# A change to a kernel

A Trainium2 kernel in raw Bass. Each change is traced through the code before it is run; then its result is given, and at the end why.

## The inputs

From the reference program:

~~~python
kernel_name = 'mk_metaformer_d1_conv_nchw512_r4_dc0041'
~~~

The reference program's inputs, by name, type and shape:

~~~text
x: float32 [16, 128, 28, 28]
L0_conv_dw_w: float32 [128, 1, 3, 3]
L0_conv_dw_b: float32 [128]
L0_conv_bn1_g: float32 [128]
L0_conv_bn1_b: float32 [128]
L0_conv_bn1_m: float32 [128]
L0_conv_bn1_v: float32 [128]
L0_conv_pw_w: float32 [128, 128, 1, 1]
L0_conv_pw_b: float32 [128]
L0_conv_bn2_g: float32 [128]
L0_conv_bn2_b: float32 [128]
L0_conv_bn2_m: float32 [128]
L0_conv_bn2_v: float32 [128]
L0_ffn_Wr: float32 [128, 8]
L0_ffn_W1: float32 [8, 128, 512]
L0_ffn_b1: float32 [8, 512]
L0_ffn_W2: float32 [8, 512, 128]
L0_ffn_b2: float32 [8, 128]
~~~

## The kernel

This version passes the check below. Parts that the changes do not touch are left out, as marked.

~~~python
from contextlib import ExitStack
import concourse.bass as bass
from concourse import mybir
ALU = mybir.AluOpType
ACT = mybir.ActivationFunctionType
AX_X = mybir.AxisListType.X
F32 = mybir.dt.float32
F16 = mybir.dt.float16
I32 = mybir.dt.int32
U32 = mybir.dt.uint32
ds = bass.ds
B, C, H, W = 16, 128, 28, 28
HW = H * W
P = 112
TPI = HW // P
TILES = B * TPI
N = B * HW
E, F, CAP = 8, 512, 1024
SB = CAP // 128
FT = F // 128
ROW = C + E + 2
INV, SHIFT = C + E, C + E + 1
HALF = HW // 2
LINES = H // 2
PW = W + 2
HS = CAP // 2
HC = C // 2
LOWER = (LINES + 2) * PW
DW_THRESH, PW_THRESH = 4.0, 0.001
BN_EPS, LN_C_EPS, LN_T_EPS = 1e-5, 1e-6, 1e-5
BANK_TILES = (range(4), range(4, TPI))
PE_TAPS = 6
TAPS = [(dy, dx) for dy in range(3) for dx in range(3)]
DVE_TAPS = len(TAPS) - PE_TAPS
LOOP_FIRST, LOOP_END, LAST_PAIR = 4, B // 2 - 1, B // 2 + 1
LAST, LAST_BUT_ONE = B - 1, B - 2
ROUNDS = 16
OFFSET = HW / 2
LIMIT = float(CAP - B * OFFSET)
UNROLL = 5
BUFS = 4
ENDS = 4
FIRST_OF_SUMS = (0, 2, 5)
FOLDS_BEHIND = {3: range(0, 4), 4: range(4, 10), 5: range(10, B)}
FOLDS_AT_LAST = (range(0, 1), range(1, 3), range(3, B))
STORES_AMONG_BLOCKS = 1
LAST_TILES = (TPI - 1) * B
HALVES = ((0, 4), (4, 8))
FIRST_PIECES = ((0, 1), (1, 4), (4, 8))
def pieces(e):
    return FIRST_PIECES if e == 0 else HALVES
def pieces_before(e):
    return sum(len(pieces(k)) for k in range(e))
def found(e, half):
    return pieces_before(e) + len(pieces(e)) - 1 + half
def slot_steps(e):
    return e * 6 + pieces_before(e)
def steps(eng, step):
    for pair in range(LOOP_FIRST):
        for u in range(2):
            step(pair, u)
    with eng.Fori(LOOP_FIRST, LOOP_END) as pair:
        for u in range(2):
            step(pair, u)
    for pair in range(LOOP_END, LAST_PAIR):
        for u in range(2):
            step(pair, u)
    step(LAST_PAIR, 0)
def image(pair, u, lag):
    o = u - lag
    img, use = pair * 2 + o, pair + o // 2
    active = not isinstance(pair, int) or 0 <= img < B
    return active, img, o % 2, use
def since(number, first):
    return not isinstance(number, int) or number >= first
def build(nc, x, dw_w, dw_b, bn1_g, bn1_b, bn1_m, bn1_v, pw_w, pw_b, bn2_g, bn2_b, bn2_m, bn2_v,
          Wr, W1, b1, W2, b2, out):
    x_d = x.rearrange("b c h w -> c b (h w)")
    out_d = out.rearrange("b c h w -> c b (h w)")
    w1_d = W1.rearrange("e d f -> d e f")
    w2_d = W2.rearrange("e (t p) d -> p e t d", p=128)
    with ExitStack() as ctx:
        def sb(name, shape, dt=F32):
            return ctx.enter_context(nc.sbuf_tensor(name, shape, dt))
        def sem(name):
            return ctx.enter_context(nc.semaphore(name))
        def pair_of(name):
            return [sem(f"{name}{q}") for q in range(2)]
        rows_dram = nc.dram_tensor("token_rows", (N, ROW), F32).ap()
        y_dram = nc.dram_tensor("moe_sum", (N, C), F32).ap()
        mid_dram = nc.dram_tensor("moe_sum_mid", (N, C), F32).ap()
        late_dram = nc.dram_tensor("moe_sum_late", (N, C), F32).ap()
        mid_t = mid_dram.rearrange("(i p t) c -> p i t c", p=P, t=TPI)
        late_t = late_dram.rearrange("(i p t) c -> p i t c", p=P, t=TPI)
        rows_t = rows_dram.rearrange("(i p t) c -> p i t c", p=P, t=TPI)
        y_t = y_dram.rearrange("(i p t) c -> p i t c", p=P, t=TPI)
        psA, psB, psC, psD = (ctx.enter_context(nc.psum_tensor(f"ps{n}", [128, 2, 512], F32)) for n in "ABCD")
        ident = sb("ident", [128, 128])
        ones = sb("ones", [128, 128])
        avg = sb("avg", [128, 128])
        before = sb("before", [P, P], F16)
        same_expert = sb("same_expert", [128, 128])
        mod_i = sb("mod_i", [128, 128], I32)
        tile_row = sb("tile_row", [P, P])
        part_i = sb("part_i", [P, 3], I32)
        tile_col = sb("tile_col", [P, 1])
        slot_row = sb("slot_row", [P, CAP], F16)
        slot_col = sb("slot_col", [128, SB])
        round_bits = sb("round_bits", [128, 4], I32)
        eps_c = sb("eps_c", [128, 1])
        eps_t = sb("eps_t", [128, 1])
        warm = sb("warm", [128, 2])
        prm = sb("prm", [128, 10])
        fold = sb("fold", [128, 12])
        taps_w = sb("taps_w", [128, 9])
        taps_turned = sb("taps_turned", [128, 9])
        ident_half = sb("ident_half", [128, HC])
        tap_diag = sb("tap_diag", [128, PE_TAPS, HC])
        tap_turned = sb("tap_turned", [128, PE_TAPS, HC])
        pw_raw = sb("pw_raw", [128, 128])
        pw_T = sb("pw_T", [128, 128])
        pw_masked = sb("pw_masked", [128, 2, 128])
        wr_raw = sb("wr_raw", [128, E])
        wr_c = sb("wr_c", [128, E])
        b1_raw = sb("b1_raw", [E * FT, 128])
        b1_T = sb("b1_T", [128, E * FT])
        b2_rows = sb("b2_rows", [128, E, C])
        x_in = sb("x_in", [128, 2, HW])
        x_res = sb("x_res", [128, 2, HW])
        x_pad = sb("x_pad", [128, 2, (H + 2) * PW])
        ln_tok = sb("ln_tok", [P, 2, TPI * C])
        st = sb("st", [P, 2 * TPI, 6])
        sm = sb("sm", [P, 7, 2 * TPI])
        ln_sm, row_sm = sm[:, :, 0:TPI], sm[:, :, TPI:2 * TPI]
        work = sb("work", [128, 8 * HW])
        conv, act1, act2, x1 = (work[:, 2 * HW * n:2 * HW * (n + 1)].rearrange("c (q n) -> c q n", q=2) for n in range(4))
        limits = sb("limits", [128, 2])
        keep1 = sb("keep1", [128, 2])
        keep2 = sb("keep2", [128, 2])
        x1_all = sb("x1_all", [128, N])
        rows = sb("rows", [P, 2, TPI * ROW])
        logits = sb("logits", [P, TILES * E])
        dist = sb("dist", [128, HW])
        junk = work[:, 0:2 * HW].bitcast(mybir.dt.bfloat16).rearrange("c (k n) -> c k n", n=HW)
# ... lines 145 to 215 left out
        s_ma, s_mb, s_mom, s_inv, s_sc = (sem(n) for n in ("sums_ready", "squares_ready", "moments", "inverses", "scales"))
        s_t2, s_pad, s_conv, s_taken, s_tap, s_h1, s_sg1, s_kp1, s_wm = (sem(n) for n in (
            "ln_channels", "padded", "conv_sums", "conv_taken", "taps_added", "act1_ready", "act1_signs", "keep1_ready", "pw_masked_ready"))
        s_pw, s_h2, s_sg2, s_kp2, s_x1 = (sem(n) for n in (
            "pw_sums", "act2_ready", "act2_signs", "keep2_ready", "x1_ready"))
        s_x1c = pair_of("x1_kept")
        s_xtu = pair_of("lower_half_turned")
        s_t3, s_m3, s_std3, s_n3, s_rl = (sem(n) for n in (
            "row_tokens", "row_stats", "row_std", "rows_taken", "row_logits"))
        s_rows = pair_of("rows_stored")
        s_yz, s_lz = sem("y_zeroed"), sem("late_y_zeroed")
        s_yin = [sem(f"sums_loaded{k}") for k in range(B)]
        s_fd, s_fk = sem("sums_turned"), sem("sums_added")
        s_sp, s_sd, s_se, s_cand, s_cnt, s_tot, s_rnd = (sem(n) for n in (
            "search_turned", "search_math", "exps_summed", "candidates", "counted", "totals", "rounds"))
        s_ltt, s_ltc = sem("logits_turned"), sem("logits_T_ready")
        s_dist, s_tie1, s_pm, s_own, s_g, s_idx = (sem(n) for n in (
            "slot_distances", "ties_before", "slot_math", "tile_ranks_ready", "slot_ranks", "slots_found"))
        s_gat = [[sem(f"rows_gathered_h{h}_{k}") for k in range(BUFS)] for h in range(2)]
        s_sca = pair_of("rows_scattered")
        s_w1, s_w2 = pair_of("w1_loaded"), pair_of("w2_loaded")
        s_pt, s_ptc, s_l1, s_gelu, s_l2, s_yb, s_yr = (sem(n) for n in (
            "picked_turned", "picked_T_ready", "hidden_sums", "hidden_ready", "out_sums", "out_biased", "out_rows"))
        s_b2 = sem("b2_loaded")
        s_ge, s_gt = sem("gate_exp"), sem("gate_ready")
        s_fo = [sem(f"out_stored{k}") for k in range(ENDS)]
        s_ft, s_fa = sem("final_turned"), sem("final_added")
        s_tapn, s_sdi, s_pd, s_odd, s_sgn = (sem(n) for n in (
            "inner_taps", "search_inner", "slot_count", "odd_dist_ready", "signs_summed"))
        s_bits, s_nest, s_fit, s_end = (sem(n) for n in ("next_bits", "nested_ready", "fitting_ready", "search_end"))
        s_pool, s_act, s_pe = sem("pool_past_waits"), sem("act_past_waits"), sem("pe_past_waits")
        s_pn = sem("picked_normed")
        s_need, s_landed = sem("blocks_needed"), sem("last_blocks_landed")
        s_blk = [sem(f"last_block_scattered{b}") for b in range(SB)]
        s_lg, s_lx = sem("last_logits"), sem("last_rows_turned")
        ctx.enter_context(nc.allow_low_precision(reason="a partition's counts are whole numbers up to HW: fp16 holds them exactly"))
        block = ctx.enter_context(nc.Block())
        @block.sync
        def _(sp):
            def load_x(img, q):
                sp.dma_start(x_in[:, q:q + 1, :], x_d[:, ds(img, 1), :]).then_inc(s_xin[q], 16)
            load_x(0, 0)
            for n, src in enumerate((bn1_g, bn1_b, bn1_m, bn1_v, bn2_g, bn2_b, bn2_m, bn2_v, dw_b, pw_b)):
                sp.dma_start(prm[:, n:n + 1], src.rearrange("(c a) -> c a", a=1)).then_inc(s_prm, 16)
            taps_d = dw_w.rearrange("c a h w -> c (a h w)")
            sp.dma_start(taps_w[:, :], taps_d).then_inc(s_prm, 16)
            sp.dma_start(taps_turned[0:HC, :], taps_d[HC:C, :]).then_inc(s_prm, 16)
            sp.dma_start(taps_turned[HC:C, :], taps_d[0:HC, :]).then_inc(s_prm, 16)
            load_x(1, 1)
            def store_rows(img, q):
                sp.wait_ge(s_rl, img + 1)
                sp.dma_start(rows_t[:, ds(img, 1), :, :].rearrange("p i t c -> p (i t) c"),
                             rows[:, q, :].rearrange("p (t c) -> p t c", c=ROW)).then_inc(s_rows[q], 16)
            def step(pair, u):
                on, img, q, use = image(pair, u, 6)
                if on:
                    store_rows(img, q)
                on, img, q, use = image(pair, u, 1)
                if on:
                    sp.wait_ge(s_pad, img * 2 + 2)
                    for to, of in ((0, HC), (HC, 0)):
                        sp.dma_start(x_turned[to:to + HC, q, :], x_pad[of:of + HC, q, LINES * PW:LINES * PW + LOWER])\
                            .then_inc(s_xtu[q], 16)
                on, img, q, use = image(pair, u, -2)
                if on and since(img, 2):
                    sp.wait_ge(s_t1, img * 2 - 2)
                    load_x(img, q)
                on, img, q, use = image(pair, u, 3)
                if on:
                    sp.wait_ge(s_x1, img + 1)
                    sp.dma_start(x1_all[:, ds(img * HW, HW)], x1[:, q, :]).then_inc(s_x1c[q], 16)
                on, img, q, use = image(pair, u, 1)
                if on:
                    if since(img, 2):
                        sp.wait_ge(s_x1, img - 1)
                    sp.dma_start(x_res[:, q:q + 1, :], x_d[:, ds(img, 1), :]).then_inc(s_xres[q], 16)
                    if isinstance(img, int) and img == 0:
                        sp.wait_ge(s_const, 1)
                    sp.dma_start(y_t[:, ds(img, 1), :, :].rearrange("p i t c -> p (i t) c"),
                                 zero_rows.rearrange("p (t c) -> p t c", c=C)).then_inc(s_yz, 16)
            steps(sp, step)
            for img in range(B - 3, B):
                store_rows(img, img % 2)
            def load_w(e, q):
                sp.dma_start(w1[:, q:q + 1, :], w1_d[:, ds(e, 1), :]).then_inc(s_w1[q], 16)
                sp.dma_start(w2[:, q, :].rearrange("p (t d) -> p t d", d=C),
                             w2_d[:, ds(e, 1), :, :].rearrange("p e t d -> p (e t) d")).then_inc(s_w2[q], 16)
            load_w(0, 0)
            sp.dma_start(b2_rows[:, :, :], b2.rearrange("(a e) d -> a e d", a=1).to_broadcast([128, E, C])).then_inc(s_b2, 16)
            load_w(1, 1)
            for img in range(B):
                sp.dma_start(mid_t[:, ds(img, 1), :, :].rearrange("p i t c -> p (i t) c"),
                             zero_rows.rearrange("p (t c) -> p t c", c=C)).then_inc(s_lz, 16)
            for img in range(B):
                sp.dma_start(late_t[:, ds(img, 1), :, :].rearrange("p i t c -> p (i t) c"),
                             zero_rows.rearrange("p (t c) -> p t c", c=C)).then_inc(s_lz, 16)
            def load_sums(of, img):
                sp.dma_start(sums_in[img].rearrange("p (t c) -> p t c", c=C),
                             of[:, ds(img, 1), :, :].rearrange("p i t c -> p (i t) c")).then_inc(s_yin[img], 16)
            for e in range(2, E):
                if e == 5:
                    sp.wait_ge(s_sca[0], 16 * SB)
                    sp.wait_ge(s_sca[1], 16 * SB)
                    for q in range(2):
                        sp.wait_ge(s_rows[q], 16 * B // 2)
                        sp.wait_ge(s_x1c[q], 16 * B // 2)
                    for img in range(B - 2):
                        load_sums(y_t, img)
                sp.wait_ge(s_l2, (e - 1) * 2)
                load_w(e, e % 2)
                if e == 6:
                    sp.wait_ge(s_idx, pieces_before(E))
                    for img in range(B - 2, B):
                        load_sums(y_t, img)
            sp.wait_ge(s_sca[0], 3 * 16 * SB)
            sp.wait_ge(s_sca[1], 2 * 16 * SB)
            for img in range(B):
                sp.wait_ge(s_fd, 2 * img + 2)
                load_sums(mid_t, img)
            sp.wait_ge(s_sca[0], 4 * 16 * SB)
            sp.wait_ge(s_sca[1], 3 * 16 * SB)
            sp.wait_ge(s_need, 2)
            def load_late(img):
                sp.wait_ge(s_fd, 2 * (B + img) + 2)
                at = LAST_TILES + img
                sp.wait_ge(s_landed, sp.value_load(need[at:at + 1, 0:1], min_val=1, max_val=SB))
                load_sums(late_t, img)
            for img in range(B):
                load_late(img)
            sp.wait_ge(s_landed, SB)
            for k in range(ENDS):
                sp.wait_ge(s_fo[k], 16 * B // ENDS)
            for q in range(2):
                sp.wait_ge(s_rows[q], 16 * B // 2)
        @block.gpsimd
        def _(pool):
            nc.gpsimd.memset(ident[:, :], 0.0)
            nc.gpsimd.memset(eps_c[:, :], LN_C_EPS)
            nc.gpsimd.memset(eps_t[:, :], LN_T_EPS).then_inc(s_cz, 1)
            pool.wait_ge(s_cz, 1)
            nc.gpsimd.affine_select(out=ident[:, :], in_=ident[:, :], compare_op=ALU.not_equal, fill=1.0,
                                    base=0, pattern=[[-1, 128]], channel_multiplier=1).then_inc(s_ident, 1)
            nc.gpsimd.memset(avg[:, :], 1.0 / C).then_inc(s_avg, 1)
            nc.gpsimd.memset(ones[:, :], 1.0)
            nc.gpsimd.memset(limits[:, 0:1], -DW_THRESH)
            nc.gpsimd.memset(limits[:, 1:2], -PW_THRESH)
            nc.gpsimd.memset(cnt[:, 0:3], -OFFSET)
            nc.gpsimd.memset(cnt[:, 3:4], 0.0)
            nc.gpsimd.memset(sign_sum[:, :], 0.0)
            nc.gpsimd.memset(x_pad[:, :, :], 0.0)
            nc.gpsimd.memset(zero_rows, 0.0)
            nc.gpsimd.iota(tile_row[:, :], pattern=[[1, TPI], [TPI, B]], base=0, channel_multiplier=0,
                           allow_small_or_imprecise_dtypes=True)
            nc.gpsimd.iota(part_i[:, 0:1], pattern=[[0, 1]], base=0, channel_multiplier=1)
            nc.gpsimd.iota(mod_i[:, :], pattern=[[-1, 128]], base=128, channel_multiplier=1)
            nc.gpsimd.iota(round_bits[:, :], pattern=[[1, 4]], base=0, channel_multiplier=0)
            nc.gpsimd.iota(slot_row[:, :], pattern=[[1, CAP]], base=0, channel_multiplier=0,
                           allow_small_or_imprecise_dtypes=True)
            nc.gpsimd.iota(slot_col[:, :], pattern=[[128, SB]], base=0, channel_multiplier=1,
                           allow_small_or_imprecise_dtypes=True).then_inc(s_const, 1)
            def gather(e, half):
                k = e % BUFS
                if e >= BUFS and half == 0:
                    pool.wait_ge(s_pt, (e - BUFS) * 2 + 2)
                    pool.wait_ge(s_ge, e - BUFS + 1)
                pool.wait_ge(s_idx, pieces_before(e) + 1 if e == 0 and half == 0 else found(e, half))
                pool.sem_inc(s_pool, 1)
                for b in range(4 * half, 4 * half + 4):
                    if (e, b) == (0, 1):
                        pool.wait_ge(s_idx, found(e, half))
                    nc.gpsimd.indirect_dma_start(
                        out=picked_in[k][:, b, :], out_offset=None, in_=rows_dram,
                        in_offset=bass.IndirectOffsetOnAxis(ap=slot_idx[:, e, b:b + 1], axis=0),
                    ).then_inc(s_gat[half][k], 16)
            def scatter(e):
                q = e % 2
                if e not in FIRST_OF_SUMS:
                    pool.wait_ge(s_sca[1 - q], (e + 1) // 2 * (16 * SB))
                elif e > 0:
                    pool.wait_ge(s_lz, 2 * 16 * B)
                if e in (3, 6):
                    pool.wait_ge(s_sca[q], e // 2 * (16 * SB))
                sums = (y_dram, mid_dram, late_dram)[sum(e >= first for first in FIRST_OF_SUMS[1:])]
                for b in range(SB):
                    if b % 4 == 0:
                        pool.wait_ge(s_yr, e * 2 + (b // 4 + 1))
                        pool.sem_inc(s_pool, 1)
                    at = bass.IndirectOffsetOnAxis(ap=slot_idx[:, e, b:b + 1], axis=0)
                    if e == E - 1:
                        nc.gpsimd.indirect_dma_start(out=sums, out_offset=at, in_=y_rows[:, q, b, :],
                                                     in_offset=None, compute_op=ALU.add).then_inc(s_blk[b], 16)
                    elif e in FIRST_OF_SUMS:
                        nc.gpsimd.indirect_dma_start(out=sums, out_offset=at, in_=y_rows[:, q, b, :],
                                                     in_offset=None).then_inc(s_sca[q], 16)
                    else:
                        nc.gpsimd.indirect_dma_start(out=sums, out_offset=at, in_=y_rows[:, q, b, :],
                                                     in_offset=None, compute_op=ALU.add).then_inc(s_sca[q], 16)
            pool.wait_ge(s_ltc, 3)
            by_expert = logits_T[:, :].rearrange("p (e k) -> p e k", e=E)
            nc.gpsimd.tensor_tensor(by_expert, top[0:P, :].unsqueeze(2).to_broadcast([P, E, P]), by_expert, ALU.subtract)\
                .then_inc(s_dist, 1)
            for q in range(2):
                pool.wait_ge(s_rows[q], 16 * B // 2)
            pool.wait_ge(s_yz, 16 * B)
            for e in range(3):
                gather(e, 0)
                gather(e, 1)
            scatter(0)
            for e in (3, 4):
                gather(e, 0)
                gather(e, 1)
            scatter(1)
            gather(5, 0)
            gather(5, 1)
            scatter(2)
            gather(6, 0)
            gather(6, 1)
            scatter(3)
            gather(7, 0)
            scatter(4)
            scatter(5)
            gather(7, 1)
            scatter(6)
            scatter(7)
        @block.scalar
        def _(act):
            act.dma_start(pw_raw[:, :], pw_w.rearrange("o c h w -> o (c h w)")).then_inc(s_w, 16)
            act.dma_start(wr_raw[:, :], Wr).then_inc(s_w, 16)
            act.dma_start(b1_raw[:, :], b1.rearrange("e (t f) -> (e t) f", f=128)).then_inc(s_w, 16)
            act.wait_ge(s_cz, 1)
            nc.scalar.activation(warm[:, 0:1], eps_c[:, :], ACT.Sqrt)
            def copy_rows(img, q, use, logits_of=row_logits):
                if since(img, 2):
                    act.wait_ge(s_rows[q], use * 16)
                for a, tiles in enumerate(BANK_TILES):
                    act.wait_ge(s_t3, img * 2 + a + 1)
                    nc.scalar.activation(rows_v[:, q, tiles.start:tiles.stop, 0:C], row_tiles[:, tiles.start:tiles.stop, :], ACT.Copy)
                nc.scalar.activation(rows_v[:, q, :, C:C + E], logits_of, ACT.Copy).then_inc(s_n3, 1)
            def step(pair, u):
                k = pair * 2 + u
                on1, img1, q1, _ = image(pair, u, 1)
                on2, img2, q2, _ = image(pair, u, 2)
                on3, img3, q3, _ = image(pair, u, 3)
                on5, img5, q5, use5 = image(pair, u, 5)
                on6, img6, _, _ = image(pair, u, 6)
                if on1 or on6:
                    act.wait_ge(s_mom, k)
                if on1:
                    nc.scalar.activation(ln_sm[:, 4, :], ln_sm[:, 3, :], ACT.Sqrt, bias=eps_c[0:P, :],
                                         scale=1.0 / C).then_inc(s_std1, 1)
                if on6:
                    nc.scalar.activation(row_sm[:, 4, :], row_sm[:, 3, :], ACT.Sqrt, bias=eps_t[0:P, :],
                                         scale=1.0 / C).then_inc(s_std3, 1)
                if isinstance(img1, int) and img1 == 0:
                    act.wait_ge(s_bnv, 1)
                    nc.scalar.activation(fold[:, 2:4], fold[:, 0:2], ACT.Sqrt).then_inc(s_bns, 1)
                if on3:
                    if since(img3, 1):
                        act.wait_ge(s_kp1, img3)
                        act.wait_ge(s_sg2, img3)
                    act.wait_ge(s_h1, img3 + 1)
                    nc.scalar.activation(signs[:, :], act1[:, q3, :], ACT.Sign, bias=limits[:, 0:1],
                                         accum_out=keep1[:, 0:1]).then_inc(s_sg1, 1)
                if on5:
                    copy_rows(img5, q5, use5)
                if on1:
                    act.wait_ge(s_sc, k)
                    if since(img1, 2):
                        act.wait_ge(s_t2, img1 * 2 - 2)
                    for tiles in BANK_TILES:
                        for t in tiles:
                            ins = nc.scalar.activation(ln_tok[:, q1, t * C:(t + 1) * C], ln_tiles[:, t, :], ACT.Identity,
                                                       bias=ln_sm[:, 6, t:t + 1], scale=ln_sm[:, 5, t:t + 1])
                        ins.then_inc(s_n1, 1)
                if isinstance(img1, int) and img1 == 0:
                    act.wait_ge(s_wps, 1)
                    nc.scalar.activation(pw_T[:, :], psD[:, 0, 0:128], ACT.Copy)
                    nc.scalar.activation(b1_T[:, :], psD[:, 0, 128:128 + E * FT], ACT.Copy).then_inc(s_wsb, 1)
                if on1:
                    if isinstance(img1, int) and img1 == 0:
                        act.wait_ge(s_const, 1)
# ... lines 497 to 534 left out
            def count_signs(r, last=False):
                act.wait_ge(s_cand, r + 1)
                for column, lo in ((3, 0),) if last else ((3, 0), (2, HALF)):
                    value = 0 if last else column
                    ins = nc.scalar.activation(signs[:, lo:HW] if column == 3 else signs2[:, :], odd_dist[:, lo:HW].bitcast(F32),
                                               ACT.Sign, bias=cand[:, value:value + 1].bitcast(F32), scale=-1.0,
                                               accum_out=sign_sum[:, column:column + 1])
                ins.then_inc(s_sgn, 1)
            def take_logits(a):
                act.wait_ge(s_ltt, a + 1)
                nc.scalar.activation(logits_T[:, a * 4 * P:(a + 1) * 4 * P], psD[0:P, a, 0:4 * P],
                                     ACT.Copy).then_inc(s_ltc, 1)
# ... lines 547 to 563 left out
            def take_turned(e, h):
                act.wait_ge(s_pt, e * 2 + h + 1)
                nc.scalar.activation(picked_T[:, h * HS:(h + 1) * HS], psA[:, h, :], ACT.Copy).then_inc(s_ptc, 1)
            def gate_exps(e):
                for h in range(2):
                    act.wait_ge(s_gat[h][e % BUFS], e // BUFS * (8 * SB) + 8 * SB)
                if since(e, 1):
                    act.wait_ge(s_gt, e)
                act.sem_inc(s_act, 1)
                nc.scalar.activation(gate_e[:, :], picked_in[e % BUFS][:, :, C + e:C + e + 1].rearrange("s b a -> s (b a)"),
                                     ACT.Exp, bias=neg_max[:, ds(e, 1)]).then_inc(s_ge, 1)
            def last_gate_exps(h):
                e = E - 1
                act.wait_ge(s_gat[h][e % BUFS], e // BUFS * (8 * SB) + 8 * SB)
                if h == 0:
                    act.wait_ge(s_gt, e)
                act.sem_inc(s_act, 1)
                nc.scalar.activation(gate_e[:, 4 * h:4 * h + 4],
                                     picked_in[e % BUFS][:, 4 * h:4 * h + 4, C + e:C + e + 1].rearrange("s b a -> s (b a)"),
                                     ACT.Exp, bias=neg_max[:, ds(e, 1)]).then_inc(s_ge, 1)
            def load_gelu(k=0):
                nc.scalar.activation(warm[:, k:k + 1], eps_c[:, :], ACT.Gelu)
            def gelus(e, h, some=range(FT)):
                for f in some:
                    act.wait_ge(s_l1, e * (2 * FT) + (h * FT + f + 1))
                    act.sem_inc(s_act, 1)
                    nc.scalar.activation(hid[:, f, h * HS:(h + 1) * HS], hidden_bank[f], ACT.Gelu,
                                         bias=b1_T[:, ds(e * FT + f, 1)]).then_inc(s_gelu, 1)
            def expert(e):
# ... lines 593 to 602 left out
                elif e == E - 1:
# ... lines 604 to 609 left out
                    gelus(e, 1)
                else:
                    for h in range(2):
                        gelus(e, h)
# ... lines 614 to 625 left out
            def store_image(img):
                act.wait_ge(s_fa, img + 1)
                act.dma_start(out_d[:, ds(img, 1), :], o_img[img % ENDS]).then_inc(s_fo[img % ENDS], 16)
# ... lines 629 to 636 left out
        def _(pe):
            pe.wait_ge(s_ident, 1)
            def turn_weights():
                pe.wait_ge(s_avg, 1)
                pe.wait_ge(s_w, 48)
                nc.tensor.transpose(psD[:, 0, 0:128], pw_raw[:, :], ident[:, :])
                nc.tensor.transpose(psD[:, 0, 128:128 + E * FT], b1_raw[:, :], ident[0:E * FT, 0:E * FT])
                nc.tensor.matmul(psD[:, 0, 384:384 + E], avg[:, :], wr_raw[:, :], start=True, stop=True).then_inc(s_wps, 1)
            def conv_taps(img, q, use):
# ... lines 646 to 652 left out
                for n in range(PE_TAPS):
                    dy, dx = TAPS[n]
                    for half, weights, lines in ((0, tap_diag, x_pad_v), (1, tap_turned, x_turned_v)):
                        for row in range(2):
                            of = slice(row * HC, row * HC + HC)
                            col = row if half == 0 else 1 - row
                            ins = nc.tensor.matmul(psC[col * HC:col * HC + HC, half, 0:HALF].rearrange("c (h w) -> c h w", w=W),
                                                   weights[of, n, :], lines[of, q, dy:dy + LINES, dx:dx + W],
# ... lines 661 to 707 left out
            def turn_rows(img, q, logits_to=row_logits):
                pe.wait_ge(s_x1, img + 1)
                for t in range(TPI):
                    ins = nc.tensor.transpose(row_tiles[:, t, :], x1[:, q, t * P:(t + 1) * P], ident[:, :])
                    if t == BANK_TILES[0][-1]:
                        ins.then_inc(s_t3, 1)
                if isinstance(img, int) and img == LAST:
                    ins.then_inc(s_lx, 1)
                for t in range(TPI):
                    ins = nc.tensor.matmul(logits_to[:, t, :], x1[:, q, t * P:(t + 1) * P], wr_c[:, :],
                                           start=True, stop=True)
                ins.then_inc(s_t3, 1)
# ... lines 720 to 740 left out
            def spread(n, column):
                return nc.tensor.transpose(psB[:, 0, n * 128:(n + 1) * 128], column.to_broadcast([128, 128]), ident[:, :])
            pe.wait_ge(s_sd, 3)
            spread(2, mcol[:, :]).then_inc(s_sp, 1)
            def totals(r):
                pe.wait_ge(s_sgn, r + 1)
                nc.tensor.matmul(psA[:, 0, 0:4], half_same[:, :], sign_sum[:, :], start=True, stop=False)
                pe.wait_ge(s_cnt, r + 1)
                nc.tensor.matmul(psA[:, 0, 0:4], same16[:, :], cnt[:, :], start=False, stop=True).then_inc(s_tot, 1)
# ... lines 750 to 754 left out
            totals(ROUNDS - 1)
            pe.wait_ge(s_sd, 6)
            spread(3, tcol[:, 3:4])
            spread(0, tcol[:, 0:1])
            spread(1, tcol[:, 1:2]).then_inc(s_sp, 1)
            def ties(e):
                pe.wait_ge(s_pm, slot_steps(e) + 3)
                nc.tensor.matmul(psD[0:P, 0, 124:126], before[:, :], s_run[:, :, P - 1], start=True, stop=True).then_inc(s_tie1, 1)
            def slot_ranks(e):
                for number, (lo, hi) in enumerate(pieces(e)):
                    pe.wait_ge(s_own, pieces_before(e) + number + 1)
                    for b in range(lo, hi):
                        to = psA[:, 1, 0:P + 2] if (e, b) == (0, 0) else psD[:, b // 4, (b % 4) * 128:(b % 4) * 128 + P + 2]
                        ins = nc.tensor.matmul(to, s_in[:, b * 128:(b + 1) * 128], s_abs[:, :], start=True, stop=True)
                    ins.then_inc(s_g, 1)
            def turn_picked(e, h):
                if e == 1:
                    pe.wait_ge(s_yb, 1)
                pe.wait_ge(s_pn, e * 2 + h + 1)
                for b in range(4):
                    ins = nc.tensor.transpose(psA[:, h, b * 128:(b + 1) * 128], picked_in[e % BUFS][:, h * 4 + b, 0:C], ident[:, :])
                ins.then_inc(s_pt, 1)
            def keep_busy(n):
                for _ in range(n):
                    nc.tensor.matmul(psC[:, 0, :], same16[0:P, :], slot_row[:, 0:512], start=True, stop=True)
            pe.wait_ge(s_ltc, 2)
            ties(0)
            slot_ranks(0)
            pe.wait_ge(s_h2, 2 * B)
            keep_busy(4)
            pe.wait_ge(s_idx, pieces_before(1))
            ties(1)
            keep_busy(4)
            slot_ranks(1)
            keep_busy(6)
            def hidden(e, q, h, after, some=range(FT)):
                pe.wait_ge(s_ptc, e * 2 + h + 1)
                for f in some:
                    if h == 1:
                        pe.wait_ge(s_gelu, e * (2 * FT) + f + 1)
                    elif since(e, 1):
                        if f < 2:
                            pe.wait_ge(s_gelu, e * (2 * FT) + f - 3)
                        else:
                            pe.wait_ge(s_yb, e * 2 + f - 3)
                    nc.tensor.matmul(hidden_bank[f], w1[:, q, f * 128:(f + 1) * 128], picked_T[:, h * HS:(h + 1) * HS],
                                     start=True, stop=True).then_inc(s_l1, 1)
                    if f in after:
                        after[f](2 if e == 0 else e + 3)
            def down(e, q, h):
                first = isinstance(e, int) and e in (0, E - 1) and h == 0
                pe.wait_ge(s_gelu, e * (2 * FT) + FT if first else e * (2 * FT) + (FT + 3 + h))
                for b in range(4):
                    lo = h * HS + b * 128
                    for f in range(FT):
                        ins = nc.tensor.matmul((psA if first else psC)[:, h, b * C:(b + 1) * C], hid[:, f, lo:lo + 128],
                                               w2[:, q, f * C:(f + 1) * C], start=(f == 0), stop=(f == FT - 1))
                ins.then_inc(s_l2, 1)
            def first_ties(e):
                pe.wait_ge(s_idx, pieces_before(e))
                ties(e)
            def first_expert():
                turn_picked(0, 0)
                pe.wait_ge(s_w1[0], 16)
                hidden(0, 0, 0, {1: first_ties, 3: slot_ranks})
                turn_picked(0, 1)
                hidden(0, 0, 1, {}, range(2))
                pe.wait_ge(s_w2[0], 16)
                down(0, 0, 0)
                hidden(0, 0, 1, {}, range(2, FT))
                first_ties(3)
                down(0, 0, 1)
                slot_ranks(3)
                for h in range(2):
                    turn_picked(1, h)
            def turn_sums(turn, img):
                number, region = turn * B + img, fold_regions[turn][img % 2]
                pe.wait_ge(s_yin[img], 16 * turn + 16)
                for a, tiles in enumerate(BANK_TILES):
                    if number >= 2:
                        pe.wait_ge(s_fk, number * 2 + a - 3)
                    for t in tiles:
                        ins = nc.tensor.transpose(region[:, a, (t % 4) * P:(t % 4 + 1) * P],
                                                  sums_in[img][:, t * C:(t + 1) * C], ident[0:P, 0:P])
                    ins.then_inc(s_fd, 1)
            def expert(e, q, use, ahead, another):
                pe.wait_ge(s_w1[q], use * 16 + 16)
                for h in range(2):
                    hidden(e, q, h, {})
                if another:
                    for h in range(2):
                        turn_picked(e + 1, h)
                if ahead:
                    first_ties(e + 3)
                pe.wait_ge(s_w2[q], use * 16 + 16)
                down(e, q, 0)
                if ahead:
                    slot_ranks(e + 3)
                down(e, q, 1)
                if e in FOLDS_BEHIND:
                    pe.wait_ge(s_ptc, (e + 1) * 2 + 2)
                    for img in FOLDS_BEHIND[e]:
                        turn_sums(0, img)
                    pe.wait_ge(s_fk, 2 * FOLDS_BEHIND[e].stop)
            def last_expert(e, q, use):
                pe.wait_ge(s_w1[q], use * 16 + 16)
                pe.wait_ge(s_idx, pieces_before(E))
                turn_picked(e, 0)
                hidden(e, q, 0, {})
                for img in FOLDS_AT_LAST[0]:
                    turn_sums(1, img)
                pe.wait_ge(s_w2[q], use * 16 + 16)
                down(e, q, 0)
                for img in FOLDS_AT_LAST[1]:
                    turn_sums(1, img)
                turn_picked(e, 1)
                pe.wait_ge(s_fk, 2 * (B + FOLDS_AT_LAST[1].stop))
                hidden(e, q, 1, {})
                down(e, q, 1)
                for img in FOLDS_AT_LAST[2]:
                    turn_sums(1, img)
            first_expert()
            for e in range(1, E - 1):
                expert(e, e % 2, e // 2, e + 3 < E, e + 2 < E)
            last_expert(E - 1, (E - 1) % 2, (E - 1) // 2)
            pe.wait_ge(s_fk, 4 * B)
            pe.wait_ge(s_ptc, E * 2)
            pe.wait_ge(s_gelu, E * 2 * FT)
            pe.wait_ge(s_yb, 2 * E)
            for img in range(B):
                pe.wait_ge(s_yin[img], 3 * 16)
                if img >= ENDS:
                    pe.wait_ge(s_fa, img - (ENDS - 1))
                for t in range(TPI):
                    ins = nc.tensor.transpose(end_regions[img % ENDS][:, t // 4, (t % 4) * P:(t % 4 + 1) * P],
                                              sums_in[img][:, t * C:(t + 1) * C], ident[0:P, 0:P])
                ins.then_inc(s_ft, 1)
        @block.vector
        def _(dve):
            def stats(img):
                for a, tiles in enumerate(BANK_TILES):
                    dve.wait_ge(s_t1, img * 2 + a + 1)
                    for t in tiles:
                        ins = nc.vector.bn_stats(st[:, t, :], ln_tiles[:, t, :])
                ins.then_inc(s_m1, 1)
            def row_stats(img, q):
                dve.wait_ge(s_n3, img + 1)
                for t in range(TPI):
                    ins = nc.vector.bn_stats(st[:, TPI + t, :], rows_v[:, q, t, 0:C])
                ins.then_inc(s_m3, 1)
            def columns(on_ln, on_row):
                return slice(0 if on_ln else TPI, 2 * TPI if on_row else TPI)
            def moments_a(ln, row, cols):
                if ln is not None:
                    dve.wait_ge(s_m1, ln + 1)
                if row is not None:
                    dve.wait_ge(s_m3, row + 1)
                nc.vector.tensor_tensor(sm[:, 1, cols], st[:, cols, 1], st[:, cols, 4], ALU.subtract)
                nc.vector.tensor_tensor(sm[:, 2, cols], st[:, cols, 2], st[:, cols, 5], ALU.add)
                nc.vector.tensor_tensor(sm[:, 0, cols], st[:, cols, 1], st[:, cols, 4], ALU.add).then_inc(s_ma, 1)
            def moments_b(number, cols):
                dve.wait_ge(s_ma, number + 1)
                nc.vector.scalar_tensor_tensor(sm[:, 1, cols], sm[:, 1, cols], C / 4.0, sm[:, 1, cols], ALU.mult, ALU.mult)\
                    .then_inc(s_mb, 1)
            def moments_c(number, cols):
                dve.wait_ge(s_mb, number + 1)
                nc.vector.tensor_tensor(sm[:, 3, cols], sm[:, 1, cols], sm[:, 2, cols], ALU.add).then_inc(s_mom, 1)
            def inverse(ln, row, cols):
                if ln is not None:
                    dve.wait_ge(s_std1, ln + 1)
                if row is not None:
                    dve.wait_ge(s_std3, row + 1)
                nc.vector.reciprocal(sm[:, 5, cols], sm[:, 4, cols]).then_inc(s_inv, 1)
            def shift(number, cols):
                dve.wait_ge(s_inv, number + 1)
                nc.vector.scalar_tensor_tensor(sm[:, 6, cols], sm[:, 0, cols], -0.5, sm[:, 5, cols], ALU.mult, ALU.mult)\
                    .then_inc(s_sc, 1)
            def tap(q, n, h, first):
                dy, dx = TAPS[PE_TAPS + n]
                y0, lines = (h * LINES, LINES) if first else (0, H)
                o = conv[:, q, y0 * W:(y0 + lines) * W].rearrange("c (h w) -> c h w", w=W)
                acc = psC[:, h, 0:HALF].rearrange("c (h w) -> c h w", w=W) if first else o
                return nc.vector.scalar_tensor_tensor(o, x_pad_v[:, q, y0 + dy:y0 + dy + lines, dx:dx + W],
                                                      taps_w[:, PE_TAPS + n:PE_TAPS + n + 1], acc, ALU.mult, ALU.add)
            def first_tap(img, q, h):
                dve.wait_ge(s_conv, img + 1)
                if since(img, 2):
                    dve.wait_ge(s_h1, img - 1)
                ins = tap(q, 0, h, True).then_inc(s_taken, 1)
                if DVE_TAPS == 1 and h == 1:
                    dve.wait_ge(s_taken, img * 2 + 2)
                    dve.sem_inc(s_tap, 1)
            def later_tap(img, q, n):
                if n == 1:
                    dve.wait_ge(s_taken, img * 2 + 2)
                else:
                    dve.wait_ge(s_tapn, img * (DVE_TAPS - 2) + n - 1)
                tap(q, n, 0, False).then_inc(s_tapn if n < DVE_TAPS - 1 else s_tap, 1)
            pv = prm[:, 0:8].rearrange("c (n k) -> c k n", k=4)
            def setup_first():
                dve.wait_ge(s_prm, 16 * 13)
                nc.vector.tensor_scalar(fold[:, 0:2], pv[:, 3, :], BN_EPS, None, ALU.add).then_inc(s_bnv, 1)
                nc.vector.tensor_tensor(fold[:, 6:8], prm[:, 8:10], pv[:, 2, :], ALU.subtract).then_inc(s_tiny, 1)
# ... lines 958 to 991 left out
            def row_logits_of(img, raw, scales):
                lg = logits[:, :].rearrange("p (t k) -> p t k", t=TPI)[:, :, ds(img * E, E)]
                return nc.vector.tensor_tensor(lg, raw, scales[:, 5, :].unsqueeze(2).to_broadcast([P, TPI, E]), ALU.mult)
            def finish_rows(q, scales):
                raw = rows_v[:, q, :, C:C + E]
                nc.vector.tensor_tensor(raw, raw, scales[:, 5, :].unsqueeze(2).to_broadcast([P, TPI, E]), ALU.mult)
                nc.vector.tensor_copy(rows_v[:, q, :, INV:SHIFT + 1], scales[:, 5:7, :].rearrange("p n t -> p t n")).then_inc(s_rl, 1)
            def step(pair, u):
# ... lines 1000 to 1006 left out
                if on1 or on6:
                    now = columns(on1, on6)
                    inverse(img1 if on1 else None, img6 if on6 else None, now)
                    shift(k - 1, now)
                if isinstance(img1, int) and img1 == 0:
# ... lines 1012 to 1036 left out
                if on0 or on5:
                    new = columns(on0, on5)
                    moments_a(img0 if on0 else None, img5 if on5 else None, new)
                    moments_b(k, new)
                    moments_c(k, new)
# ... lines 1042 to 1106 left out
            def count(column, value, n, offset):
                return nc.vector.tensor_scalar(junk[:, column, 0:n], dist[:, 0:n], value.bitcast(F32), -offset, ALU.is_lt, ALU.add,
                                               accum_out=cnt[:, column:column + 1])
# ... lines 1110 to 1146 left out
            def col(n, e):
                return bc[0:P, n, ds(e, 1)]
            def slots_a(e):
                distances, steps = logits_T[:, ds(e * P, P)], slot_steps(e)
                nc.vector.tensor_scalar(s_eq[:, :], distances, col(0, e), None, ALU.is_equal).then_inc(s_pm, 1)
                nc.vector.tensor_scalar(s_lt[:, :], distances, col(0, e), None, ALU.is_lt).then_inc(s_pm, 1)
                dve.wait_ge(s_pm, steps + 1)
                nc.vector.tensor_tensor_scan(s_run[:, 1, :], ones[0:P, 0:P], s_eq[:, :], 0.0, ALU.mult, ALU.add)
                dve.wait_ge(s_pm, steps + 2)
                nc.vector.tensor_tensor_scan(s_run[:, 0, :], ones[0:P, 0:P], s_lt[:, :], 0.0, ALU.mult, ALU.add).then_inc(s_pm, 1)
            less_ahead, ties_ahead = psD[0:P, 0, 124:125], psD[0:P, 0, 125:126]
            def slots_b(e):
                steps = slot_steps(e)
                dve.wait_ge(s_tie1, e + 1)
                nc.vector.tensor_scalar(s_tie[:, :], s_run[:, 1, :], ties_ahead, col(1, e), ALU.add, ALU.min).then_inc(s_pm, 1)
                nc.vector.tensor_scalar(s_edge[:, 0:1], ties_ahead, col(1, e), less_ahead, ALU.min, ALU.add).then_inc(s_pm, 1)
                dve.wait_ge(s_pm, steps + 4)
                nc.vector.scalar_tensor_tensor(s_edge[:, 1:2], s_run[:, 0, P - 1:P], less_ahead, s_tie[:, P - 1:P],
                                               ALU.add, ALU.add).then_inc(s_pm, 1)
                nc.vector.scalar_tensor_tensor(s_abs[:, 0:P], s_run[:, 0, :], less_ahead, s_tie[:, :], ALU.add, ALU.add)
            def blocks_needed(e):
                last = slice(LAST_TILES, P)
                dve.wait_ge(s_pm, slot_steps(e) + 6)
                nc.vector.tensor_scalar(need[last, :], s_edge[last, 1:2], 1.0, 127.0, ALU.max, ALU.add).then_inc(s_need, 1)
                dve.wait_ge(s_need, 1)
                nc.vector.tensor_scalar(need[last, :], need[last, :], 7, None, ALU.logical_shift_right).then_inc(s_need, 1)
            def slots_in(e, number):
                lo, hi = pieces(e)[number]
                slots, steps = slice(lo * 128, hi * 128), slot_steps(e)
                dve.wait_ge(s_pm, steps + 5)
                nc.vector.tensor_scalar(s_from[:, slots], slot_row[:, slots], s_edge[:, 0:1], None, ALU.is_ge)
                dve.wait_ge(s_pm, steps + 6)
                nc.vector.tensor_scalar(s_to[:, slots], slot_row[:, slots], s_edge[:, 1:2], None, ALU.is_lt).then_inc(s_pm, 1)
                dve.wait_ge(s_pm, steps + 7 + number)
                nc.vector.tensor_tensor(s_in[:, slots], s_from[:, slots], s_to[:, slots], ALU.mult).then_inc(s_own, 1)
            def slots_out(e, number):
                lo, hi = pieces(e)[number]
                ranks = (psA if (e, number) == (0, 0) else psD)[:, :, :].rearrange("p a (b k) -> p (a b) k", k=128)
                ranks = ranks[:, 4:5, :] if (e, number) == (0, 0) else ranks[:, lo:hi, :]
                blocks, done = slice(lo, hi), (pieces_before(e) + number) * 3
                dve.wait_ge(s_g, pieces_before(e) + number + 1)
# ... lines 1188 to 1196 left out
            def slots_c(e):
                for number in range(len(pieces(e))):
                    slots_in(e, number)
            def slots_d(e):
                for number in range(len(pieces(e))):
                    slots_out(e, number)
            def norm_picked(e, h):
                k = e % BUFS
                dve.wait_ge(s_gat[h][k], e // BUFS * (8 * SB) + 8 * SB)
                for b in range(4 * h, 4 * h + 4):
                    row = picked_in[k][:, b, :]
                    ins = nc.vector.tensor_scalar(row[:, 0:C], row[:, 0:C], row[:, INV:INV + 1], row[:, SHIFT:SHIFT + 1],
                                                  ALU.mult, ALU.add)
                ins.then_inc(s_pn, 1)
# ... lines 1211 to 1229 left out
            def bias_out(e, h):
                dve.wait_ge(s_l2, e * 2 + h + 1)
                sums = psA if isinstance(e, int) and e in (0, E - 1) and h == 0 else psC
                nc.vector.tensor_tensor(y_sum[:, 4 * h:4 * h + 4, :], sums[:, h, :].rearrange("s (b d) -> s b d", d=C),
                                        b2_rows[:, ds(e, 1), :].to_broadcast([128, 4, C]), ALU.add).then_inc(s_yb, 1)
            def weigh(e, q, use, h):
                dve.wait_ge(s_gt, e + 1 + (h if e == E - 1 else 0))
                dve.wait_ge(s_yb, e * 2 + h + 1)
                if since(e, 2):
                    dve.wait_ge(s_sca[q], use * (16 * SB))
                nc.vector.tensor_tensor(y_rows[:, q, 4 * h:4 * h + 4, :], y_sum[:, 4 * h:4 * h + 4, :],
                                        gate[:, 4 * h:4 * h + 4].unsqueeze(2).to_broadcast([128, 4, C]), ALU.mult).then_inc(s_yr, 1)
            def add_sums(turn, img):
                for a, (lo, n) in enumerate(((0, 4 * P), (4 * P, 3 * P))):
                    dve.wait_ge(s_fd, (turn * B + img) * 2 + a + 1)
                    kept = x1_all[:, img * HW + lo:img * HW + lo + n]
                    nc.vector.tensor_tensor(kept, fold_regions[turn][img % 2][:, a, 0:n], kept, ALU.add).then_inc(s_fk, 1)
            def expert(e, q, use, ahead):
# ... lines 1248 to 1267 left out
                weigh(e, q, use, 1)
                if e in FOLDS_BEHIND:
                    for q_of in range(2):
                        dve.wait_ge(s_x1c[q_of], 16 * B // 2)
                    for img in FOLDS_BEHIND[e]:
                        add_sums(0, img)
            dve.wait_ge(s_b2, 16)
# ... lines 1275 to 1316 left out
_INS = ['x', 'L0_conv_dw_w', 'L0_conv_dw_b', 'L0_conv_bn1_g', 'L0_conv_bn1_b', 'L0_conv_bn1_m', 'L0_conv_bn1_v',
        'L0_conv_pw_w', 'L0_conv_pw_b', 'L0_conv_bn2_g', 'L0_conv_bn2_b', 'L0_conv_bn2_m', 'L0_conv_bn2_v',
        'L0_ffn_Wr', 'L0_ffn_W1', 'L0_ffn_b1', 'L0_ffn_W2', 'L0_ffn_b2']
_OUTS = [((B, C, H, W), 'float32')]
def kernel(**inputs):
# ... lines 1322 to 1327 left out
    for name in _INS:
        a = _np.ascontiguousarray(inputs[name])
        arrays[f"in_{name}_dram"] = a
        args.append(nc.dram_tensor(f"in_{name}_dram", a.shape, _mybir.dt.from_np(a.dtype), kind="ExternalInput").ap())
    for i, (shape, dtype) in enumerate(_OUTS):
        dt = _mybir.dt.from_np(_np.dtype(dtype))
        args.append(nc.dram_tensor(f"out_{i}_dram", shape, dt, kind="ExternalOutput").ap())
# ... lines 1335 to 1339 left out
~~~

## The check

Each version is built for the chip and then run in the instruction-level simulator with its race detector on. The run must end, and the outputs must be finite and agree with the reference within bounds. A version can fail by a data race, a semaphore race, a deadlock, NaN or inf, wrong values, a read of memory that it has not written, or a refusal by the build. The simulator fills memory that was never written with NaN and refuses most reads of bytes that still belong to an earlier tile. The race detector takes semaphore waits and drains, with what follows from them, as order. Queue order serves between TensorE's matmuls and transposes, except in the row-tile case below; on another engine it does not order a compute instruction's write after an earlier compute instruction's read, whatever the distance. It also counts as data races, when nothing orders them, two engines on one PSUM bank and 32-partition quadrant, reads included; two matmuls from different row tiles of one tiling mode into one bank and quadrant; and two Pool instructions in which different Q7 cores both read or both write the same 16 partitions, the cores being counted from each operand's start partition. A wait on an engine's compute instruction covers its earlier compute instructions. Most reads of SBUF or PSUM bytes last written under another tensor's name are refused, padding included.

## Change 1, to the kernel above

~~~diff
--- before.py
+++ after.py
@@ -40,8 +40,8 @@
 UNROLL = 5
 BUFS = 4
 ENDS = 4
-FIRST_OF_SUMS = (0, 2, 5)
-FOLDS_BEHIND = {3: range(0, 4), 4: range(4, 10), 5: range(10, B)}
+FIRST_OF_SUMS = (0, 3, 6)
+FOLDS_BEHIND = {4: range(0, 5), 5: range(5, 12), 6: range(12, B)}
 FOLDS_AT_LAST = (range(0, 1), range(1, 3), range(3, B))
 STORES_AMONG_BLOCKS = 1
 LAST_TILES = (TPI - 1) * B
@@ -313,8 +313,8 @@
                 sp.dma_start(sums_in[img].rearrange("p (t c) -> p t c", c=C),
                              of[:, ds(img, 1), :, :].rearrange("p i t c -> p (i t) c")).then_inc(s_yin[img], 16)
             for e in range(2, E):
-                if e == 5:
-                    sp.wait_ge(s_sca[0], 16 * SB)
+                if e == 6:
+                    sp.wait_ge(s_sca[0], 2 * 16 * SB)
                     sp.wait_ge(s_sca[1], 16 * SB)
                     for q in range(2):
                         sp.wait_ge(s_rows[q], 16 * B // 2)
@@ -328,7 +328,7 @@
                     for img in range(B - 2, B):
                         load_sums(y_t, img)
             sp.wait_ge(s_sca[0], 3 * 16 * SB)
-            sp.wait_ge(s_sca[1], 2 * 16 * SB)
+            sp.wait_ge(s_sca[1], 3 * 16 * SB)
             for img in range(B):
                 sp.wait_ge(s_fd, 2 * img + 2)
                 load_sums(mid_t, img)
@@ -393,7 +393,7 @@
                     pool.wait_ge(s_sca[1 - q], (e + 1) // 2 * (16 * SB))
                 elif e > 0:
                     pool.wait_ge(s_lz, 2 * 16 * B)
-                if e in (3, 6):
+                if e in (4, 7):
                     pool.wait_ge(s_sca[q], e // 2 * (16 * SB))
                 sums = (y_dram, mid_dram, late_dram)[sum(e >= first for first in FIRST_OF_SUMS[1:])]
                 for b in range(SB):
~~~

### Trace

1. Hunks in order.
 - Constants: `FIRST_OF_SUMS` (0, 3, 6) makes y take experts 0-2, mid 3-5, late 6-7. `FOLDS_BEHIND` moves the y folds to experts 4, 5 and 6 (images 0-4, 5-11, 12-15). Touches y_dram, mid_dram, late_dram, `sums_in`, `fold_regions`, s_fd, s_fk, s_ptc.
 - SP, y loads: moved from e == 5 to e == 6, waiting s_sca[0] at 256 and s_sca[1] at 128.
 - SP, mid loads: s_sca[1] threshold 256 becomes 384.
 - Pool `scatter`: the extra own-parity wait moves from e in (3, 6) to (4, 7).

2. Is each sum's chain of scatters ordered? Even experts count on s_sca[0], odd on s_sca[1], 128 each.
 - e=1 waits s_sca[0] at 128; e=2 waits s_sca[1] at 3//2*128 = 128, so y is a chain 0, 1, 2.
 - e=3 starts mid after s_lz at 512.
 - e=4 waits s_sca[1] at 256 (experts 1, 3) and its extra wait, s_sca[0] at 256 (0, 2).
 - e=5 waits s_sca[0] at 384.
 - e=6 starts late, s_lz already met.
 - e=7 waits s_sca[0] at 512 and s_sca[1] at 384, and then counts on s_blk.
 The Trainium skill, on why a DMA increments its semaphore by 16, warns that two DMAs in flight on one semaphore can fill each other's count. Each threshold asked for is the full total of everything issued on that semaphore so far, and two experts of one parity never overlap: 4 starts after 2, 5 after 3, 6 after 4. The extra waits are consistent with the new first experts.

3. Do the SP loads read complete sums? y needs experts 0, 1, 2: s_sca[0] at 256 and s_sca[1] at 128 are exactly those. Mid needs 3, 4, 5: s_sca[0] at 384 (0, 2, 4) and s_sca[1] at 384 (1, 3, 5). Late is gated by s_sca[0] at 512, s_need and `s_landed`. The leftover wait `sp.wait_ge(s_sca[1], 3 * 16 * SB)` is already satisfied there. Complete in every case.

4. Can the moved SP block hold up the weights? At e=6 SP waits on scatter 2 before `load_w(6, 0)`. By then load_w(2) to load_w(5) are issued, so experts 2 to 5 have their weights and scatter 2 needs only y_rows of expert 2. No cycle arises here. The `sums_in` allocation is left out, but the writes only come later in SP order than before.

5. PE folds at expert 4: `if another` is 6 < 8, so `turn_picked(5, h)` is issued before `pe.wait_ge(s_ptc, (e + 1) * 2 + 2)`, which asks 12. Experts 0-5 supply 12. Images 0-4 are turned once s_yin reaches 16, then `s_fk` at 10, five images at two each. At expert 5, `another` is 7 < 8, `turn_picked(6, h)` is issued, and the wait asks 14, which seven experts supply. Both can be met.

6. PE folds at expert 6, new in this version. The call is `expert(e, e % 2, e // 2, e + 3 < E, e + 2 < E)`; with e=6 `another` is 8 < 8, false. So `turn_picked(7, h)` is not issued in expert 6. Next, `if e in FOLDS_BEHIND` is true, and PE waits s_ptc at (6+1)*2+2 = 16.
 Who raises s_ptc? `take_turned(e, h)`, one each, after `act.wait_ge(s_pt, e * 2 + h + 1)`. For expert 7 that asks s_pt 15 and 16. s_pt rises only in `turn_picked`: (0,0), (0,1), (1,0), (1,1) in `first_expert`, and 2 to 6 from experts 1 to 5, in all 14.

7. Could the missing two come from elsewhere? The two calls for expert 7 are in `last_expert`, `turn_picked(e, 0)` and `turn_picked(e, 1)`, both behind expert 6 in PE program order. PE executes its waits in order, so those calls cannot be reached. Parts of the scalar engine's `expert` are left out, but any `take_turned(7, ...)` there waits for s_pt of at least 15, which stays at 14. The old map ended at key 5, where the same formula asked for 14.

8. Consequences: PE stops at s_ptc 14 of 16. DVE in expert 6 then blocks in `add_sums(0, 12)` on s_fd, and SP, waiting s_fd for the mid loads, stops too. No timing avoids it.

9. Forecast: the DRAM ordering and semaphore counts of the regrouped scatters close on their printed waits. The fold behind expert 6 asks for turned rows of expert 7 that PE itself produces only later; this is met on every schedule. A hang is expected, with no earlier race found in the printed lines.

Verdict before the run: it deadlocks (chance of passing: 3 in 100).

### Result

The version deadlocked.

~~~text
DeadlockException: Deadlock detected!
simulate(): machine quiescent with 14 timeline(s) still parked — deadlock:
  Core 0: PE waits for ACT, ACT waits for PE.
  The program has branches, so an instruction said to be still to come may never run.
  Core 0: PE is stuck at I-3716 (EventSemaphore, just before kernel.py:837): picked_T_ready (Sem200) is 14 and must be >= 16. ACT I-1954 (Activation, kernel.py:566) would add 1, but ACT is stuck at it; 1 more instruction would add to it.
  Core 0: ACT is stuck at I-1954 (Activation, kernel.py:566): picked_turned
~~~

## Trying a fix

Step 6 found it: PE's `picked_T_ready` wait at 16, with the count at 14, is the one behind expert 6, while ACT is parked in `take_turned`. The repair must ask only for turns already issued: two fewer when `another` is false.

~~~diff
--- before.py
+++ after.py
@@ -853,5 +853,5 @@
                 down(e, q, 1)
                 if e in FOLDS_BEHIND:
-                    pe.wait_ge(s_ptc, (e + 1) * 2 + 2)
+                    pe.wait_ge(s_ptc, (e + 1) * 2 + (2 if another else 0))
                     for img in FOLDS_BEHIND[e]:
                         turn_sums(0, img)
~~~

Experts 4 and 5 still ask for 12 and 14; expert 6 now asks for 14, which `hidden(6, ...)` already required. Every issued turn has then been copied out of `psA`, and `s_fk` at 32 precedes `turn_picked(7, 0)`. Scatters 3 to 5 do not depend on the folds behind expert 6. The remaining risk lies in the left-out `fold_regions`, `sums_in` placement and vector order inside expert 6, which the hang may have hidden. Chance of passing: 85 in 100.

The patched version passed the check.

The run confirms that the hang is gone and that the other printed hunks hold together under the check; the patched version was not run on a chip. The patch cures the fault and gives up no part of the change. At expert 6 the new wait adds no order, because `hidden(6, 6 % 2, 1, {})` already asked for 14. The worry stated with the try about `fold_regions`, `sums_in` and vector order rests on left-out lines, and the run shows no fault there.

## Why change 1 failed

The rule is one of program order: an engine must not wait for a count whose missing increments depend on instructions behind that wait in its own queue. It comes from the code, where s_ptc follows s_pt and s_pt rises only in PE's `turn_picked`. Before the change, each expert with folds also issued the turns of the next expert ahead of the wait, so the constant `+ 2` was always supplied.

A chip would be harmed too (not run): the Trainium skill's page on debugging hangs lists unsatisfiable semaphore waits as a cause.

The trace in hindsight. Steps 5, 6 and 7 hold and decided it.

Step 4 is false in "scatter 2 needs only y_rows of expert 2". On Pool it also stands behind `gather(5, 1)` and waits for s_sca[1] at 128. The s_lz wait moved to expert 3. The conclusion of no cycle there is unaffected, and the patched version ran through it.

Step 8's claim about DVE rests on the partly left-out `expert`; the message as printed does not name DVE or SP. The passing run of the patched version supports the regrouped scatters and loads of steps 2 and 3.

To carry over. When a table of loop keys is shifted so that a guarded block runs in a later iteration, recount each wait in it against all increments whose producers are issued by then, in that iteration or earlier, especially where a flag such as `another` turns the producer off.
